# A change to a kernel

A Trainium2 kernel in raw Bass. Each change is traced through the code before it is run; then its result is given, and at the end why.

## The inputs

From the reference program:

~~~python
kernel_name = 'mk_adaln_d2_jaxref_r8_752c05'
~~~

The reference program's inputs, by name, type and shape:

~~~text
L0_attn_x: float32 [8, 512, 128]
L0_attn_in_proj_w: float32 [772, 128]
L0_attn_conv_w: float32 [512, 4]
L0_attn_conv_b: float32 [512]
L0_attn_dt_bias: float32 [4]
L0_attn_A_log: float32 [4]
L0_attn_D: float32 [4]
L0_attn_norm_w: float32 [256]
L0_attn_out_proj_w: float32 [128, 256]
L0_ffn_gate_w: float32 [8, 128]
L0_ffn_W1: float32 [8, 128, 128]
L0_ffn_b1: float32 [8, 128]
L0_ffn_W2: float32 [8, 128, 128]
L0_ffn_b2: float32 [8, 128]
L0_c: float32 [8, 128]
L0_wmod: float32 [128, 768]
L1_attn_Wq: float32 [128, 128]
L1_attn_bq: float32 [128]
L1_attn_Wk: float32 [128, 128]
L1_attn_bk: float32 [128]
L1_attn_Wv: float32 [128, 128]
L1_attn_bv: float32 [128]
L1_attn_Wo: float32 [128, 128]
L1_attn_bo: float32 [128]
L1_ffn_Wr: float32 [8, 128]
L1_ffn_br: float32 [8]
L1_ffn_W1: float32 [8, 512, 128]
L1_ffn_b1: float32 [8, 512]
L1_ffn_W2: float32 [8, 128, 512]
L1_ffn_b2: float32 [8, 128]
L1_ffn_gamma: float32 [128]
L1_ffn_beta: float32 [128]
L1_c: float32 [8, 128]
L1_wmod: float32 [128, 768]
~~~

## The kernel

This version passes the check below. Parts that the changes do not touch are left out, as marked.

~~~python
from contextlib import ExitStack
import concourse.bass as bass
from concourse import mybir
P = 128
F32 = mybir.dt.float32
F32R = mybir.dt.float32r
I32 = mybir.dt.int32
U32 = mybir.dt.uint32
ALU = mybir.AluOpType
ACT = mybir.ActivationFunctionType
AX = mybir.AxisListType
NB = 8
SEQ = 512
NC = SEQ // P
NT = NB * NC
D = 128
DI = 256
NH = 4
HD = DI // NH
NTAP = 4
NE = 8
FF = 512
NG = FF // P
EPS = 1e-5
CAP = int(1.25 * NB * SEQ / NE)
NTOK = NB * SEQ
REGION = NTOK + P
TILES = 2 * NTOK // P + NE
ROW = D + 4
class Chip:
    def __init__(self, nc, a, ctx):
        self.nc, self.a, self.ctx = nc, a, ctx
        self.bank = [ctx.enter_context(nc.psum_tensor(f"bank{i}", [P, 512], F32)) for i in range(8)]
        self.S = {}
        self.base = {}
        self.retired = []
        sb = lambda name, shape, dt=F32: ctx.enter_context(nc.sbuf_tensor(name, shape, dt))
# ... lines 38 to 52 left out
        self.queue = nc.dram_tensor("queue", (NE * REGION + NE * P, ROW), F32).ap()
        self.results = nc.dram_tensor("results", (2 * NTOK + 2 * NE * P, D), F32).ap()
# ... lines 55 to 60 left out
    def expert_weights(self, ctx):
        sb = lambda name, shape: ctx.enter_context(self.nc.sbuf_tensor(name, shape, F32))
        self.w1 = sb("w1", [P, NE, FF])
        self.w2 = sb("w2", [P, NE, NG, D])
        self.b1 = sb("b1", [P, NE, FF])
        self.b2 = sb("b2", [P, NE, D])
        self.gamma, self.beta = sb("gamma", [P, D]), sb("beta", [P, D])
        self.gg, self.gb = sb("gg", [P, NB, D]), sb("gb", [P, NB, D])
        self.starts, self.tile_rows, self.pad_at = sb("starts", [P, NE]), sb("tile_rows", [P, TILES]), sb("pad_at", [P, 1])
        self.pad_rows = sb("pad_rows", [P, 2 * NE, ROW])
    def sems(self, names, counting_on=()):
        for n in names:
            self.S[n] = self.ctx.enter_context(self.nc.semaphore(n))
        for n in counting_on:
            old, stands_at = self.retired.pop(0) if self.retired else (None, 0)
            self.S[n] = self.S[old] if old else self.ctx.enter_context(self.nc.semaphore(n))
            self.base[n] = stands_at
    def wait(self, e, name, n):
        if not isinstance(n, int) or n > 0:
            e.wait_ge(self.S[name], n + self.base[name] if name in self.base else n)
    def alone(self, e, s):
        if not isinstance(s, int):
            e.nop(nofuse=True)
def bc3(ap, n, m):
    return ap.rearrange("p (h o) -> p h o", o=1).broadcast_to([P, n, m])
def conditioning(nc, k, a, ctx, spare):
    x, ident, ones, mod, rows0, gate_rows = k.x, k.ident, k.ones, k.mod, k.rows0, k.gate_rows
    bank, S = k.bank, k.S
    k.sems(("c_in", "x_in", "aw_in", "c_tanh", "c_dve", "c_mm", "c_mod", "c_gate", "c_row_mm", "c_ev_a", "c_ev_d", "c_set"))
    sb = lambda name, shape, dt=F32: ctx.enter_context(nc.sbuf_tensor(name, shape, dt))
# ... lines 91 to 93 left out
    W = 2 * 6 * D
# ... lines 95 to 98 left out
    def start_sp(sp):
        for dst, key in ((cT[:], "cT"), (wmod, "wmod"), (pick, "pick"), (ident[:], "ident")):
            sp.dma_start(dst, a[key]).then_inc(S["c_in"], 16)
        sp.dma_start(x[:], a["x"].rearrange("b (c p) d -> p (b c) d", p=P)).then_inc(S["x_in"], 16)
        for dst, key in ((k.attn_w, "attn_w"), (k.attn_b, "attn_b"), (k.bv, "bv"), (k.bo, "bo"), (k.wr, "wr"), (k.br, "br"), (k.iota, "iota")):
            sp.dma_start(dst[:], a[key]).then_inc(S["aw_in"], 16)
    def start_pool(pool):
        nc.gpsimd.memset(k.half_neg[:], -0.5)
        nc.gpsimd.memset(k.eps[:], EPS)
        nc.gpsimd.memset(ones[:], 1.0).then_inc(S["c_set"], 1)
        pool.wait_ge(S["c_set"], 1)
    def start_act(act):
        ac = nc.scalar
# ... lines 112 to 114 left out
        for h in range(4):
            ac.activation(mrow[:, h // 2, 3 * (h % 2):3 * (h % 2) + 3, :].rearrange("b k d -> b (k d)"), bank[1 + h][0:NB, 0:3 * D],
                          ACT.Copy).then_inc(S["c_mod"], 1)
        for b in range(NB):
            act.wait_ge(S["c_row_mm"], 2 * b + 2)
            src = bank[2 + 2 * (b % 3)]
            ac.activation(gate_rows[:, 1, b, :], src[:, 0:D], ACT.Copy)
            ac.activation(k.moe_rows[:, b].rearrange("p k d -> p (k d)"), src[:, D:3 * D], ACT.Copy)
            ac.activation(gate_rows[:, 2, b, :], src[:, 3 * D:4 * D], ACT.Copy).then_inc(S["c_ev_a"], 1)
    def start_dve(dve):
        v = nc.vector
        n = [0]
        def step(ins):
            n[0] += 1
            ins.then_inc(S["c_dve"], 1)
            dve.wait_ge(S["c_dve"], n[0])
        dve.wait_ge(S["c_in"], 64)
        dve.wait_ge(S["c_tanh"], 1)
        step(v.tensor_scalar(cT[:], cT[:], 0.5, None, ALU.mult))
        step(v.scalar_tensor_tensor(out=cu[:], in0=cu[:], scalar=1.0, in1=cT[:], op0=ALU.add, op1=ALU.mult))
        dve.wait_ge(S["c_mod"], 4)
        gates = mrow[:, :, 2::3, :]
        step(v.tensor_scalar(sign, gates, 0.0, 2.0, ALU.is_ge, ALU.mult))
        step(v.tensor_scalar(size, gates, -1.0, None, ALU.mult))
        step(v.tensor_tensor(size, size, gates, ALU.max))
        step(v.tensor_scalar(size, size, 0.25, None, ALU.max))
        step(v.scalar_tensor_tensor(out=gates, in0=sign, scalar=1.0, in1=size, op0=ALU.subtract, op1=ALU.mult))
        step(v.tensor_scalar(mrow[:, :, 1::3, :], mrow[:, :, 1::3, :], 1.0, None, ALU.add))
        v.tensor_copy(mod[:].rearrange("p l k b -> p (l k b)"), bank[0][:, 0:12 * NB]).then_inc(S["c_gate"], 1)
        dve.wait_ge(S["c_gate"], 1)
        for l in range(2):
            for i in (1, 4):
                step(v.tensor_scalar(mod[:, l, i, :], mod[:, l, i, :], 1.0, None, ALU.add))
        for b in range(NB):
            dve.wait_ge(S["c_row_mm"], 2 * b + 1)
            src = bank[1 + 2 * (b % 3)]
            v.tensor_copy(rows0[:, b].rearrange("p k d -> p (k d)"), src[:, 0:3 * D])
            v.tensor_copy(gate_rows[:, 0, b, :], src[:, 3 * D:4 * D]).then_inc(S["c_ev_d"], 1)
    def start_pe(pe):
        t_ = nc.tensor
# ... lines 155 to 165 left out
        for b in range(NB):
# ... lines 167 to 170 left out
            t_.matmul(lo[:, 0:3 * D], pick[:, b, :], mrow[:, 0, 0:3, :].rearrange("b k d -> b (k d)"), start=True, stop=True)
            t_.matmul(lo[:, 3 * D:4 * D], pick[:, b, :], mrow[:, 0, 5, :], start=True, stop=True).then_inc(S["c_row_mm"], 1)
            t_.matmul(hi[:], pick[:, b, :], mrow[:, 1, 2:6, :].rearrange("b k d -> b (k d)"), start=True, stop=True).then_inc(S["c_row_mm"], 1)
    return start_sp, start_pool, start_act, start_dve, start_pe
def mixer(nc, chip, a):
    x, h_all, ident, mod, ones, lg, ix, rows0, bank, S = (
        chip.x, chip.h_all, chip.ident, chip.mod, chip.ones, chip.lg, chip.ix, chip.rows0, chip.bank, chip.S)
    half_neg, eps, wait, alone = chip.half_neg[:, 0:1], chip.eps[:, 0:1], chip.wait, chip.alone
    with ExitStack() as ctx:
        def sb(name, shape, dt=F32):
            return ctx.enter_context(nc.sbuf_tensor(name, shape, dt))
# ... lines 182 to 215 left out
        zs = sb("zs", [P, 2, NC, DI])
# ... lines 217 to 219 left out
        cum = sb("cum", [P, 2, NC * NH]); tot = sb("tot", [P, 2, NC * NH])
        xc = sb("xc", [P, 2, 4, P])
        xb = sb("xb", [P, 2, 3 * P])
        lt = sb("lt", [P, 2, 4 * P]); mt = sb("mt", [P, 2, 4 * P])
        xdt = sb("xdt", [P, 2, DI]); xdw = sb("xdw", [P, 2, DI]); xd = sb("xd", [P, 2, DI])
        state = sb("state", [P, DI]); state_d = sb("state_d", [P, DI])
        y1 = sb("y1", [P, DI]); y2 = sb("y2", [P, DI]); y3 = sb("y3", [P, DI])
        yz = sb("yz", [P, 2, DI]); ysq = sb("ysq", [P, DI]); ss = sb("ss", [P, 2, 1]); sse = sb("sse", [P, 2, 1]); rr = sb("rr", [P, 2, 1])
# ... lines 228 to 241 left out
        DVE_SETUP, POOL_SETUP = 3, 29
        FIRST, LAST = -9, NT + 3
        def slots(e, body):
            for s in range(FIRST, NC):
                body(s, s // NC, s % NC, lambda lag: 0 <= s - lag < NT)
            with e.Fori(1, NB - 3) as b:
                for c in range(NC):
                    body(b * NC + c, b, c, lambda lag: True)
            for s in range((NB - 3) * NC, LAST):
                body(s, s // NC, s % NC, lambda lag: 0 <= s - lag < NT)
        def slot_begins(e, s):
            for name in ("pe_slot", "act_slot", "dve_slot", "pool_slot"):
                wait(e, name, s - 2 - FIRST + 1)
        def hv(ap):
            return ap.rearrange("p (h o) -> p h o", h=NH)
        def bc3(ap, n, m):
            return ap.rearrange("p (h o) -> p h o", o=1).broadcast_to([P, n, m])
        @block.sync
        def _(sp):
            start_sp(sp)
            for dst, key in ((wstage[:, 0, :], "w_xbc"), (cwb, "conv_w"), (wz[:], "w_zdt"), (conv_b[:], "conv_b"), (dt_b[:], "dt_b"),
                             (a_log[:], "a_log"), (d_bc[:], "d_bc"), (norm_w[:], "norm_w"), (wo[:], "w_out"),
                             (gw[:], "gate_w"), (ident4[:], "ident4"), (sel[:], "sel"), (sel127[:], "sel127")):
                sp.dma_start(dst, a[key]).then_inc(S["w_in"], 16)
            sp.wait_ge(S["w_in"], 16 * 13)
            sp.wait_ge(S["aw_in"], 16 * 7)
        @block.gpsimd
        def _(pool):
# ... lines 270 to 272 left out
            def step(ins):
                n[0] += 1
                ins.then_inc(S["set_pool"], 1)
                pool.wait_ge(S["set_pool"], n[0])
# ... lines 277 to 294 left out
            def body(s, b, c, has):
# ... lines 296 to 302 left out
                if has(1):
                    cs = (c - 1) % 4
                    if cs in (1, 2):
                        wait(pool, "s_state", s - 1)
                        alone(pool, s)
                        q = b % 2
                        g.tensor_tensor(hv(state_d[:]), hv(state[:]),
                                        bc3(tot[:, q, cs * NH:cs * NH + NH], NH, HD), ALU.mult).then_inc(S["s_sd"], 1)
                    else:
                        pool.drain().then_inc(S["s_sd"], 1)
                if has(0):
                    p, q = c % 2, b % 2
                    wait(pool, "s_xb", s + 1)
                    wait(pool, "s_smm", s - 1)
                    wait(pool, "s_y3", s - 1)
                    g.tensor_tensor(xd[:, p, :], xb[:, p, 0:DI], d_bc[:], ALU.mult).then_inc(S["s_xd"], 1)
                    g.tensor_tensor(hv(xdt[:, p, :]), hv(xb[:, p, 0:DI]), bc3(dt[:, q, c * NH:c * NH + NH], NH, HD),
                                    ALU.mult).then_inc(S["s_xdt"], 1)
                    wait(pool, "s_xdt", s + 1)
                    wait(pool, "s_lt", s + 1)
                    g.tensor_tensor(hv(xdw[:, p, :]), hv(xdt[:, p, :]),
                                    lt[:, p, :].rearrange("p (h i) -> p h i", h=NH)[:, :, P - 1:P].broadcast_to([P, NH, HD]),
                                    ALU.mult).then_inc(S["s_xdw"], 1)
                if has(-9):
                    wait(pool, "ln1_xn", t + 1)
# ... lines 328 to 350 left out
                if has(3):
# ... lines 352 to 358 left out
                    g.tensor_copy(lg[:, t3, :], lgc[:, p, :])
                pool.drain().then_inc(S["pool_slot"], 1)
            slots(pool, body)
        @block.scalar
        def _(act):
# ... lines 364 to 368 left out
            def body(s, b, c, has):
# ... lines 370 to 382 left out
                    ac.activation(ct[:, q1, c, :], bank[1][:], ACT.Tanh, scale=0.5, bias=hconv_b[:, c:c + 1]).then_inc(S["f_t"], 1)
                tr = [has(-8), has(2), has(3)]
                if any(tr):
                    wait(act, "t_mm", s - FIRST + 1)
                if tr[0] and c == 0:
                    wait(act, "h_split", b + 2)
                if has(0):
                    wait(act, "s_tr", s + 1)
                    wait(act, "s_smm", s - 1)
                    ac.activation(xb[:, c % 2, :], bank[2][:, 0:3 * P], ACT.Copy).then_inc(S["s_xb"], 1)
                if tr[1]:
                    ac.activation(yt[:, c % 2, :], bank[7][:, P:P + DI], ACT.Copy).then_inc(S["t_y"], 1)
                if tr[0]:
                    ac.activation(h_new[:, c * P:c * P + P], bank[7][:, 0:P], ACT.Identity,
                                  scale=mod[:, 0, 1, bass.ds(b + 2, 1)], bias=mod[:, 0, 0, bass.ds(b + 2, 1)]).then_inc(S["h_staged"], 1)
                if tr[0] and c == 3:
                    wait(act, "h_staged", s + 9)
                    ac.activation(h_hi[:, 3:3 + SEQ], h_new[:], ACT.Copy).then_inc(S["h_split_hi"], 1)
                if tr[2]:
                    bb = b if c == 3 else b - 1
                    ac.activation(hc[:, (c + 1) % 2, :], bank[7][:, 3 * P:4 * P], ACT.Identity,
                                  scale=mod[:, 0, 4, bass.ds(bb, 1)], bias=mod[:, 0, 3, bass.ds(bb, 1)]).then_inc(S["t_h2"], 1)
                if has(-4) and c < 2:
                    k = 2 * c + 1
                    wait(act, "z_s", (b + 1) * 4 + k - 1)
                    wait(act, "z_mm", (b + 1) * 4 + k + 1)
                    ac.activation(zu[:, 1, :], bank[0][:, 0:DI], ACT.Copy, scale=0.5)
                    ac.activation(zt[:, 1, :], bank[0][:, 0:DI], ACT.Tanh, scale=0.5).then_inc(S["z_act"], 1)
                if has(-4) and c == 2:
# ... lines 412 to 419 left out
                if has(1):
                    wait(act, "s_yz", s)
                    wait(act, "s_ss", s - 1)
                    ac.activation(ysq[:], yz[:, (c + 1) % 2, :], ACT.Square, scale=1.0 / 16, accum_out=ss[:, (c + 1) % 2, :]).then_inc(S["s_ss"], 1)
                act.drain().then_inc(S["act_slot"], 1)
            slots(act, body)
        @block.vector
        def _(dve):
            start_dve(dve)
            dve.wait_ge(S["x_in"], 16)
            dve.wait_ge(S["c_ev_d"], NB)
            dve.wait_ge(S["c_row_mm"], 2 * NB)
            dve.wait_ge(S["c_row_mm"], 2 * NB)
            dve.wait_ge(S["c_row_mm"], 2 * NB)
            dve.wait_ge(S["c_row_mm"], 2 * NB)
            dve.wait_ge(S["c_row_mm"], 2 * NB)
            dve.wait_ge(S["c_dve"], 12)
            v = nc.vector
            n = [0]
            def step(ins):
                n[0] += 1
                ins.then_inc(S["set_dve"], 1)
                dve.wait_ge(S["set_dve"], n[0])
# ... lines 443 to 448 left out
            def count(n):
                return min(n, NT) if isinstance(n, int) else n
            def y_count(b, c):
                return 3 * b + c - 1 if c else 3 * b
            def body(s, b, c, has):
# ... lines 454 to 458 left out
                if has(-9):
                    v.bn_stats(st1[:, pn, :], x[:, s + 9, :]).then_inc(S["ln1_stats"], 1)
                wait(dve, "ln1_stats", count(s + 10))
                if has(0):
                    wait(dve, "f_t", b * 4 + 4)
                    wait(dve, "s_ymm", s - 1)
                    v.scalar_tensor_tensor(out=xc[:, p], in0=ct[:, b % 2, :, c * P:c * P + P], scalar=1.0,
                                           in1=cv[:, b % 2, :, c * P:c * P + P], op0=ALU.add, op1=ALU.mult).then_inc(S["s_xc"], 1)
                if has(-9):
                    v.bn_aggr(mv1[:, pn, :], st1[:, pn, :]).then_inc(S["ln1_mv"], 1)
                def z(i):
                    k = 2 * c + i
                    wait(dve, "z_act", (b + 1) * 4 + k + 1)
                    wait(dve, "s_yz", s - 1)
                    v.tensor_tensor(dtr[:, k * NH:k * NH + NH], bank[0][:, DI:DI + NH], dt_b[:], ALU.add).then_inc(S["z_dt"], 1)
                    v.scalar_tensor_tensor(out=zs[:, q1, k, :], in0=zt[:, i, :], scalar=1.0, in1=zu[:, i, :],
                                           op0=ALU.add, op1=ALU.mult).then_inc(S["z_s"], 1)
                if has(-4) and c < 2:
                    z(0)
                if has(-4) and c == 3:
                    wait(dve, "d_tr", b + 2)
                    alone(dve, s)
                    v.tensor_copy(da_t[:, q1, 1:P], bank[4][0:16, 257:384]).then_inc(S["d_tz"], 1)
                    v.tensor_tensor_scan(cum_t[:], bank[4][0:16, 256:384], zero16[:], 1.0, ALU.mult, ALU.add).then_inc(S["d_scan"], 1)
                if has(0):
                    wait(dve, "s_bc", s + 1)
                    v.tensor_tensor_scan(lt[:, p, :], bank[3][:], ident4[:], 0.0, ALU.mult, ALU.add).then_inc(S["s_lt"], 1)
                if has(-9):
                    wait(dve, "t_mm", s - 1 - FIRST + 1)
                    wait(dve, "ln1_rs", s + 10)
                    v.tensor_scalar(xn1[:, pn, :], x[:, s + 9, :], mv1[:, pn, 0:1], rs1[:, pn, :], ALU.subtract, ALU.mult).then_inc(S["ln1_xn"], 1)
                if has(0):
                    wait(dve, "s_lt", s + 1)
                    wait(dve, "s_g", s + 1)
                    wait(dve, "s_ymm", s - 1)
                    v.tensor_tensor(mt[:, p, :].rearrange("p (h i) -> p h i", h=NH), lt[:, p, :].rearrange("p (h i) -> p h i", h=NH),
                                    bank[6][:, DI:DI + P].rearrange("p (o i) -> p o i", o=1).broadcast_to([P, NH, P]),
                                    ALU.mult).then_inc(S["s_mt"], 1)
                if has(-8) and c == 3:
                    wait(dve, "h_split_hi", b + 3)
# ... lines 499 to 502 left out
                if has(-4) and c == 3:
                    wait(dve, "d_tr2", b + 2)
                    alone(dve, s)
                    v.tensor_copy(cum[:, q1, :], bank[4][:, 384:400]).then_inc(S["d_cum"], 1)
                if has(2):
                    wait(dve, "o_mm", s - 1)
                    wait(dve, "s_rr", s - 1)
                    v.scalar_tensor_tensor(out=x[:, s - 2, :], in0=bank[4][:, 0:P], scalar=rr[:, p, :], in1=x[:, s - 2, :],
                                           op0=ALU.mult, op1=ALU.add).then_inc(S["o_x"], 1)
                if has(1):
                    wait(dve, "s_smm", s)
                    wait(dve, "s_yz", s - 1)
                    wait(dve, "s_xd", s)
                    if cs:
                        alone(dve, s)
                        v.tensor_tensor(hv(y1[:]), hv(bank[5][:, DI:2 * DI]), bc3(cum[:, qs, cs * NH:cs * NH + NH], NH, HD), ALU.mult).then_inc(S["s_y1"], 1)
                    else:
                        v.tensor_tensor(y3[:], bank[5][:, 0:DI], xd[:, pn, :], ALU.add).then_inc(S["s_y3"], 1)
                wait(dve, "o_x", count(s - 1))
                if has(2):
                    alone(dve, s)
                    v.bn_stats(st2[:, p, :], x[:, s - 2, :]).then_inc(S["ln2_stats"], 1)
                if has(1):
                    wait(dve, "s_sd", s)
                    if cs in (1, 2):
                        v.tensor_tensor(state[:], state_d[:], bank[6][:, 0:DI], ALU.add).then_inc(S["s_state"], 1)
                    elif cs == 0:
                        wait(dve, "s_y3", s)
                        v.tensor_copy(state[:], bank[6][:, 0:DI]).then_inc(S["s_state"], 1)
                    if cs:
                        wait(dve, "s_y1", y_count(b, c))
                        v.tensor_tensor(y2[:], y1[:], bank[5][:, 0:DI], ALU.add).then_inc(S["s_y2"], 1)
                if has(-4) and c == 2:
                    wait(dve, "d_ln", b + 2)
                    v.scalar_tensor_tensor(out=dt[:, q1, :], in0=dtr[:], scalar=0.0, in1=dtl[:], op0=ALU.max, op1=ALU.add).then_inc(S["d_dt"], 1)
                wait(dve, "ln2_stats", count(s - 1))
                if has(2):
                    alone(dve, s)
                    v.bn_aggr(mv2[:, p, :], st2[:, p, :]).then_inc(S["ln2_mv"], 1)
                if has(1) and cs:
                    wait(dve, "s_y2", y_count(b, c))
                    v.tensor_tensor(y3[:], y2[:], xd[:, pn, :], ALU.add).then_inc(S["s_y3"], 1)
                if has(-4) and c == 3:
                    wait(dve, "d_mm", b + 2)
                    alone(dve, s)
                    v.tensor_copy(tot[:, q1, :], bank[4][:, 400:416]).then_inc(S["d_tot"], 1)
                if has(3):
                    wait(dve, "r_mm", s - 2)
                    v.tensor_copy(lgc[:, pn, :], bank[4][:, P:P + NE]).then_inc(S["r_lg"], 1)
                wait(dve, "r_lg", count(s - 2))
                if has(-4) and c == 2:
                    wait(dve, "d_dt", b + 2)
                    alone(dve, s)
                    v.tensor_tensor(dax[:], dt[:, q1, :], a_neg[:], ALU.mult).then_inc(S["d_dta"], 1)
                if has(1):
                    wait(dve, "s_y3", s)
                    wait(dve, "t_mm", s - 1 - FIRST + 1)
                    if isinstance(s, int):
                        v.tensor_tensor(yz[:, pn, :], y3[:], zs[:, qs, cs, :], ALU.mult).then_inc(S["s_yz"], 1)
                    else:
                        alone(dve, s)
                        v.tensor_tensor(yz[:, pn, :], y3[:], zs[:, qs, cs, :], ALU.mult).then_inc(S["s_yz"], 1)
                if has(3):
                    v.max(mx[:, pn, :], lgc[:, pn, :]).then_inc(S["r_mx"], 1)
                wait(dve, "r_mx", count(s - 2))
                wait(dve, "ln2_rs", count(s - 1))
                wait(dve, "t_mm", s - 1 - FIRST + 1)
                if has(2):
                    v.tensor_scalar(xn2[:, p, :], x[:, s - 2, :], mv2[:, p, 0:1], rs2[:, p, :], ALU.subtract, ALU.mult).then_inc(S["ln2_xn"], 1)
                if has(3):
                    v.max_index(mi[:, pn, :], mx[:, pn, :], lgc[:, pn, :]).then_inc(S["r_mi"], 1)
                if has(3):
                    wait(dve, "r_mi", s - 2)
                    v.tensor_copy(ix[:, s - 3, :], mi[:, pn, 0:2])
                if has(1) and cs == 3:
                    dve.drain().then_inc(S["s_state"], 1)
                dve.drain().then_inc(S["dve_slot"], 1)
            slots(dve, body)
        @block.tensor
        def _(pe):
            start_pe(pe)
            pe.wait_ge(S["c_ev_d"], NB)
# ... lines 585 to 588 left out
            def split3(dst, l_hi, l_lo, r_hi, r_lo, first, last):
                t_.matmul(dst, l_hi, r_hi, start=first, stop=False)
                t_.matmul(dst, l_lo, r_hi, start=False, stop=False)
                return t_.matmul(dst, l_hi, r_lo, start=False, stop=last)
            def body(s, b, c, has):
                slot_begins(pe, s)
                p, pn = c % 2, (c + 1) % 2
                q, q1 = b % 2, (b + 1) % 2
                def z(i):
                    k = 2 * c + i
                    wait(pe, "z_dt", (b + 1) * 4 + k)
                    split3(bank[0][:, 0:DI + NH], h_hi[:, 3 + k * P:3 + k * P + P], h_lo[:, 3 + k * P:3 + k * P + P],
                           wz_hi[:], wz_lo[:], True, True).then_inc(S["z_mm"], 1)
                if has(-4) and c == 0:
                    wait(pe, "h_split", b + 2)
                if has(-4) and c < 2:
                    z(0)
                if has(-4):
                    wait(pe, "f_t", s + 4)
                    for k in range(NTAP):
# ... lines 609 to 611 left out
                if has(-8) or has(2) or has(3):
                    for name, n in (("h_staged", s + 8), ("t_y", s - 2), ("t_h2", s - 3)):
                        wait(pe, name, min(n, NT) if isinstance(n, int) else n)
                    if has(2):
                        wait(pe, "s_yz", s - 1)
                        for k in range(2):
                            mm = t_.transpose(bank[7][:, P + k * P:2 * P + k * P], yz[:, p, k * P:k * P + P], ident[:])
# ... lines 619 to 621 left out
                    if has(-8):
                        wait(pe, "ln1_xn", s + 9)
                        mm = t_.transpose(bank[7][:, 0:P], xn1[:, p, :], ident[:])
                    mm.then_inc(S["t_mm"], 1)
                else:
                    pe.drain().then_inc(S["t_mm"], 1)
                if has(-4) and c == 3:
                    wait(pe, "d_da", b + 2)
# ... lines 630 to 632 left out
                if has(0):
                    wait(pe, "s_xc", s + 1)
                    wait(pe, "s_xb", s)
                    wait(pe, "s_lt", s)
                    wait(pe, "d_tz", b + 1)
                    for k in range(3):
                        mm = t_.transpose(bank[2][:, k * P:k * P + P], xc[:, p, k, :], ident[:])
                    mm.then_inc(S["s_tr"], 1)
                    for h in range(NH):
                        mm = t_.matmul(bank[3][:, h * P:h * P + P], sel[:, (c * NH + h) * P:(c * NH + h + 1) * P], da_t[:, q, :],
                                       start=True, stop=True)
                    mm.then_inc(S["s_bc"], 1)
                    wait(pe, "s_mt", s)
                    wait(pe, "s_state", s - 1)
                    t_.matmul(bank[6][:, DI:DI + P], xc[:, p, 2, :], xc[:, p, 3, :], start=True, stop=True).then_inc(S["s_g"], 1)
                if has(-4) and c < 2:
                    z(1)
                if has(-4) and c == 3:
                    wait(pe, "d_scan", b + 2)
                    alone(pe, s)
# ... lines 653 to 655 left out
                    wait(pe, "r_lg", s - 4 + 1)
                    if has(-4) and c == 3:
                        wait(pe, "d_cum", b + 2)
                    for k in range(2):
                        mm = t_.matmul(bank[4][:, 0:P], yt[:, p, k * P:k * P + P], wo8[:, b - 1 if c < 2 else b, k, :], start=(k == 0), stop=(k == 1))
                    mm.then_inc(S["o_mm"], 1)
                if has(1):
                    cs = (c - 1) % 4
                    wait(pe, "s_mt", s)
                    wait(pe, "s_xdt", s)
                    wait(pe, "s_y3", s - 1)
                    for h in range(NH):
                        mm = t_.matmul(bank[5][:, h * HD:h * HD + HD], mt[:, pn, h * P:h * P + P], xdt[:, pn, h * HD:h * HD + HD],
                                       start=True, stop=True)
                    if cs:
                        wait(pe, "s_state", s - 1)
                        mm = t_.matmul(bank[5][:, DI:2 * DI], xc[:, pn, 3, :], state[:], start=True, stop=True)
                    mm.then_inc(S["s_ymm"], 1)
                    if cs < 3:
                        wait(pe, "s_xdw", s)
                        if has(0):
                            wait(pe, "s_mt", s + 1)
                        t_.matmul(bank[6][:, 0:DI], xb[:, pn, DI:DI + P], xdw[:, pn, :], start=True, stop=True).then_inc(S["s_smm"], 1)
                    else:
                        pe.drain().then_inc(S["s_smm"], 1)
                if has(-4) and c == 3:
                    wait(pe, "d_cum", b + 2)
                    if has(2):
                        wait(pe, "o_x", s - 2 + 1)
                    t_.matmul(bank[4][:, 400:416], sel127[:], cum[:, q1, :], start=True, stop=True).then_inc(S["d_mm"], 1)
                if has(3):
                    wait(pe, "t_h2", s - 3 + 1)
                    wait(pe, "r_lg", s - 3)
                    wait(pe, "o_x", s - 2 + 1 if has(2) else s - 3 + 1)
                    if has(-4) and c == 3:
                        wait(pe, "d_tot", b + 2)
                    t_.matmul(bank[4][:, P:P + NE], hc[:, pn, :], gw[:], start=True, stop=True).then_inc(S["r_mm"], 1)
                pe.drain().then_inc(S["pe_slot"], 1)
            slots(pe, body)
    chip.retired = [(n, NT) for n in (
# ... lines 696 to 699 left out
def l0_experts(nc, k, a):
    x, h_all, ones, lg, ix, bank, S = k.x, k.h_all, k.ones, k.lg, k.ix, k.bank, k.S
    wait, alone = k.wait, k.alone
    k.sems(("g_step", "g_cnt", "g_flag", "g_in", "g_sh", "g_exp", "g_comb", "g_hmm", "g_hev", "g_ymm", "g_acc", "g_gated", "g_x"))
    with ExitStack() as ctx:
        sb = lambda name, shape, dt=F32: ctx.enter_context(nc.sbuf_tensor(name, shape, dt))
# ... lines 706 to 711 left out
        def any_expert_kept(e):
            e.wait_ge(S["g_flag"], 1)
            return e.value_load(flag[0:1, 0:1], min_val=0, max_val=1) != 0
        @block.vector
        def _(dve):
            v = nc.vector
            n = [0]
            def step(ins):
                n[0] += 1
                ins.then_inc(S["g_step"], 1)
                dve.wait_ge(S["g_step"], n[0])
# ... lines 723 to 731 left out
            with dve.If(any_expert_kept(dve)):
                step(v.tensor_reduce(peak[:], lg[:], AX.X, ALU.max))
                v.tensor_tensor(ex[:], lg[:], bc3(peak[:], NT, NE), ALU.subtract).then_inc(S["g_sh"], 1)
                dve.wait_ge(S["g_exp"], 1)
                step(v.tensor_reduce(total[:], ex[:], AX.X, ALU.add))
# ... lines 737 to 759 left out
        def _(sp):
            with sp.If(any_expert_kept(sp)):
                for dst, key in ((w1, "g_w1"), (w2, "g_w2"), (b1, "g_b1"), (b2, "g_b2")):
                    sp.dma_start(dst[:], a[key]).then_inc(S["g_in"], 16)
                sp.wait_ge(S["g_in"], 64)
# ... lines 765 to 768 left out
                def sequence(b):
                    wait(pool, "g_acc", (b + 1) * NE * NC)
                    wait(pool, "g_x", b)
                    alone(pool, b)
                    for c in range(NC):
                        ins = g.tensor_tensor(gated[:, c, :], acc[:, 0, c, :], k.gate_rows[:, 0, b, :], ALU.mult)
                    ins.then_inc(S["g_gated"], 1)
                    wait(pool, "g_gated", b + 1)
                    alone(pool, b)
                    g.tensor_tensor(x[:, bass.ds(b * NC, NC), :], x[:, bass.ds(b * NC, NC), :], gated[:], ALU.add).then_inc(S["g_x"], 1)
# ... lines 779 to 788 left out
                def sequence(b):
                    for e in range(NE):
                        wait(act, "g_hmm", b * NE + e + 1)
                        alone(act, b)
                        ac.activation(ht[:, e % 2, :], bank[e % 2][:], ACT.Relu, bias=b1[:, e:e + 1]).then_inc(S["g_hev"], 1)
# ... lines 794 to 803 left out
                def hidden(b, e):
                    wait(pe, "g_hev", b * NE + e)
                    t_.matmul(bank[e % 2][:], w1[:, e, :], h_all[:, b, :], start=True, stop=True).then_inc(S["g_hmm"], 1)
                def sequence(b):
                    hidden(b, 0)
                    for e in range(NE):
                        wait(pe, "g_hev", b * NE + e + 1)
                        wait(pe, "g_acc", (b * NE + e) * NC)
                        for c in range(NC):
                            y = bank[4 + e % 2][:, c * P:c * P + P]
                            t_.matmul(y, ht[:, e % 2, c * P:c * P + P], w2[:, e, :], start=True, stop=False)
                            mm = t_.matmul(y, ones[0:1, :], b2[:, e, :], start=False, stop=True)
                        mm.then_inc(S["g_ymm"], 1)
                        if e + 1 < NE:
                            hidden(b, e + 1)
# ... lines 819 to 821 left out
def attention(nc, k, a):
    x, h_all, ident, mod, lg, bank, S = k.x, k.h_all, k.ident, k.mod, k.lg, k.bank, k.S
    wait, alone = k.wait, k.alone
# ... lines 825 to 829 left out
    with ExitStack() as ctx:
        sb = lambda name, shape, dt=F32: ctx.enter_context(nc.sbuf_tensor(name, shape, dt))
# ... lines 832 to 850 left out
        def run(e, body):
            body(-1, True, False, False, False)
            body(0, True, True, False, False)
            body(1, True, True, True, False)
            body(2, True, True, True, True)
            with e.Fori(3, NB - 1) as s:
                body(s, True, True, True, True)
            body(NB - 1, False, True, True, True)
            body(NB, False, False, True, True)
            body(NB + 1, False, False, False, True)
        def rows(s):
            return bass.ds(s * NC, NC)
        @block.sync
        def _(sp):
            for dst, key in ((dest[:], "dest"), (tri[:], "tri"), (k.filled[:], "queue_starts")):
                sp.dma_start(dst, a[key]).then_inc(S["l_in"], 16)
            sp.wait_ge(S["l_in"], 48)
            for dst, key in ((k.gamma, "gamma"), (k.beta, "beta"), (k.pad_rows, "pad_rows"), (k.starts, "queue_starts"), (k.tile_rows, "tile_rows"), (k.pad_at, "pad_at"),
                             (k.w1, "w1"), (k.b1, "b1"), (k.w2, "w2"), (k.b2, "b2")):
                sp.dma_start(dst[:], a[key]).then_inc(S["l_in"], 16)
            sp.wait_ge(S["l_in"], 16 * 13)
            sp.dma_start(k.queue[NE * REGION:, :].rearrange("(e p) r -> p e r", p=P), k.pad_rows[:, NE:, :]).then_inc(S["l_in"], 16)
            sp.wait_ge(S["l_in"], 16 * 14)
# ... lines 874 to 923 left out
        def _(act):
            ac = nc.scalar
            act.wait_ge(S["a_set"], 1)
            def body(s, A, B, C, Q):
# ... lines 928 to 930 left out
                if C:
                    wait(act, "ot_mm", s)
                    ac.activation(oT[:], bank[0][:], ACT.Copy).then_inc(S["ot_ev"], 1)
                if B:
                    wait(act, "q_mm", s + 1)
# ... lines 936 to 938 left out
                if Q:
                    wait(act, "b_row", s - 1)
                    alone(act, s)
                    ac.activation(row[:, :, 1, 0:D], row[:, :, 0, 0:D], ACT.Copy)
                    ac.activation(h4_rows[:, rows(s - 2), :], row[:, :, 0, 0:D], ACT.Copy).then_inc(S["b_rows"], 1)
                for c in range(NC):
                    if B:
# ... lines 946 to 959 left out
        def _(dve):
# ... lines 961 to 964 left out
            def body(s, A, B, C, Q):
# ... lines 966 to 1010 left out
                if B:
                    for c in range(NC):
                        wait(dve, "p_t", NC * s + c + 1)
                        v.tensor_copy(pt[:, :, c * P:c * P + P], bank[7 if c % 2 == 0 else 3][:].rearrange("p (k q) -> p k q", k=NC)).then_inc(S["p_ev"], 1)
                    wait(dve, "op_x", NC * s)
                    alone(dve, s)
# ... lines 1017 to 1019 left out
                    def step(ins):
                        n[0] = n[0] + 1
                        ins.then_inc(S["q_step"], 1)
                        wait(dve, "q_step", n[0])
# ... lines 1024 to 1137 left out
def l1_experts(nc, k, a, out):
    x, ident, bank, S, filled, w1, w2, b1, b2 = k.x, k.ident, k.bank, k.S, k.filled, k.w1, k.w2, k.b1, k.b2
    wait, alone = k.wait, k.alone
    UN = 8
# ... lines 1142 to 1146 left out
    with ExitStack() as ctx:
        sb = lambda name, shape, dt=F32: ctx.enter_context(nc.sbuf_tensor(name, shape, dt))
# ... lines 1149 to 1158 left out
        def rounds(e, body):
            for s in range(-2, UN):
                body(s, s % UN, s // UN, lambda lag: 0 <= s - lag < TILES)
            with e.Fori(1, TILES // UN - 1) as i:
                for c in range(UN):
                    body(i * UN + c, c, i, lambda lag: True)
            for s in range(TILES - UN, TILES + 1):
                body(s, s % UN, s // UN, lambda lag: 0 <= s - lag < TILES)
        def expert(e, t):
            at = tile_e[0:1, t:t + 1] if isinstance(t, int) else tile_e[0:1, bass.ds(t, 1)]
            return e.value_load(at, min_val=0, max_val=NE - 1)
# ... lines 1170 to 1174 left out
            def load(t, c, rnd):
                wait(sp, f"y_out{c}", 16 * rnd)
                at = tile_at[0:1, t:t + 1] if isinstance(t, int) else tile_at[0:1, bass.ds(t, 1)]
                r = sp.value_load(at, min_val=0, max_val=(NE * REGION + NE * P) - P)
                sp.dma_start(xg[:, c, :], k.queue[bass.ds(r, P), :]).then_inc(S[f"tile_in{c}"], 16)
# ... lines 1180 to 1188 left out
            def bring(b, par, rnd):
                wait(sp, "s_2", NC * (b - 1))
                for i in range(2):
                    sp.dma_start(yy[:, par, i], rv[:, i, bass.ds(b * NC, NC), :]).then_inc(S[f"y_in{par}"], 16)
            def send(b):
                wait(sp, "f_x2", b + 1)
                sp.dma_start(ov[:, bass.ds(b * NC, NC), :], x[:, bass.ds(b * NC, NC), :]).then_inc(S["e_out"], 16)
# ... lines 1196 to 1227 left out
            def scale(i, par):
                b = 2 * i + par
                wait(pool, "f_mv", NC * (b + 1))
                wait(pool, "f_rs", b)
                wait(pool, "f_n", b - 1)
                g.tensor_tensor(ve[:], mv[:, par].rearrange("p c t -> p (c t)")[:, 1::2], k.eps[:], ALU.add).then_inc(S["f_ve"], 1)
                wait(pool, "f_ve", b + 1)
                g.tensor_tensor(rs[:, par, :], ve[:], k.half_neg[:], ALU.pow).then_inc(S["f_rs"], 1)
            def join(i, par):
                b = 2 * i + par
                wait(pool, "f_n", b + 1)
                wait(pool, "f_x2", b)
                alone(pool, i)
                g.tensor_tensor(ng[:], nn[:], gg[:, b, :].rearrange("p (o d) -> p o d", o=1).broadcast_to([P, NC, D]), ALU.mult).then_inc(S["f_g"], 1)
                wait(pool, "f_g", b + 1)
                alone(pool, i)
                g.tensor_tensor(x[:, bass.ds(b * NC, NC), :], x[:, bass.ds(b * NC, NC), :], ng[:], ALU.add).then_inc(S["f_x2"], 1)
# ... lines 1245 to 1256 left out
            def tile(s, c, i, has):
                p = c % 2
                if has(-2):
                    wait(act, "x_t", s + 3)
                    wait(act, "h_mm", s + 1)
                    ac.activation(xt[:, p, :], bank[p][:, 0:P], ACT.Copy).then_inc(S["x_ev"], 1)
                if has(0):
                    wait(act, "ht_mm", s + 1)
                    wait(act, "y_mm", s - 1)
                    ac.activation(ht[:, p, :], bank[4 + p][:], ACT.Relu).then_inc(S["ht_ev"], 1)
# ... lines 1267 to 1271 left out
            def step(ins):
                n[0] += 1
                ins.then_inc(S["e_step"], 1)
                dve.wait_ge(S["e_step"], n[0])
# ... lines 1276 to 1330 left out
            def norm(i, par):
                b = 2 * i + par
                wait(dve, "f_rs", b + 1)
                wait(dve, "f_g", b)
                for c in range(NC):
                    ins = v.tensor_scalar(nn[:, c, :], tgt[:, par, c, :], mv[:, par, c, 0:1], rs[:, par, c:c + 1], ALU.subtract, ALU.mult)
                ins.then_inc(S["f_n"], 1)
# ... lines 1338 to 1376 left out
def build_program(nc, a, out):
    with ExitStack() as ctx:
        k = Chip(nc, a, ctx)
        mixer(nc, k, a)
        l0_experts(nc, k, a)
        with ExitStack() as weights:
            k.expert_weights(weights)
            attention(nc, k, a)
            l1_experts(nc, k, a, out)
def _layouts(i):
# ... lines 1387 to 1402 left out
    return {
# ... lines 1404 to 1411 left out
        "a_log": rep(np.tile(i["L0_attn_A_log"], NC)),
# ... lines 1413 to 1416 left out
        "ident": eye, "ident4": f(np.tile(eye, (1, NC))), "sel": f(sel.reshape(16, 16 * P)), "sel127": sel127,
# ... lines 1418 to 1435 left out
def kernel(**inputs):
# ... lines 1437 to 1442 left out
    for name, v in _layouts({n: _np.asarray(v) for n, v in inputs.items()}).items():
        arrays["in_" + name] = v
        args[name] = nc.dram_tensor("in_" + name, v.shape, _mybir.dt.from_np(v.dtype), kind="ExternalInput").ap()
    out = nc.dram_tensor("out_x", (NB, SEQ, D), F32, kind="ExternalOutput").ap()
# ... lines 1447 to 1450 left out
~~~

## The check

Each version is built for the chip and then run in the instruction-level simulator with its race detector on. The run must end, and the outputs must be finite and agree with the reference within bounds. A version can fail by a data race, a semaphore race, a deadlock, NaN or inf, wrong values, a read of memory that it has not written, or a refusal by the build. The simulator fills memory that was never written with NaN and refuses most reads of bytes that still belong to an earlier tile. The race detector takes semaphore waits and drains, with what follows from them, as order. Queue order serves between TensorE's matmuls and transposes, except in the row-tile case below; on another engine it does not order a compute instruction's write after an earlier compute instruction's read, whatever the distance. It also counts as data races, when nothing orders them, two engines on one PSUM bank and 32-partition quadrant, reads included; two matmuls from different row tiles of one tiling mode into one bank and quadrant; and two Pool instructions in which different Q7 cores both read or both write the same 16 partitions, the cores being counted from each operand's start partition. A wait on an engine's compute instruction covers its earlier compute instructions. Most reads of SBUF or PSUM bytes last written under another tensor's name are refused, padding included.

## Change 1, to the kernel above

~~~diff
--- before.py
+++ after.py
@@ -386,10 +386,6 @@
                     wait(act, "t_mm", s - FIRST + 1)
                 if tr[0] and c == 0:
                     wait(act, "h_split", b + 2)
-                if has(0):
-                    wait(act, "s_tr", s + 1)
-                    wait(act, "s_smm", s - 1)
-                    ac.activation(xb[:, c % 2, :], bank[2][:, 0:3 * P], ACT.Copy).then_inc(S["s_xb"], 1)
                 if tr[1]:
                     ac.activation(yt[:, c % 2, :], bank[7][:, P:P + DI], ACT.Copy).then_inc(S["t_y"], 1)
                 if tr[0]:
@@ -402,6 +398,10 @@
                     bb = b if c == 3 else b - 1
                     ac.activation(hc[:, (c + 1) % 2, :], bank[7][:, 3 * P:4 * P], ACT.Identity,
                                   scale=mod[:, 0, 4, bass.ds(bb, 1)], bias=mod[:, 0, 3, bass.ds(bb, 1)]).then_inc(S["t_h2"], 1)
+                if has(0):
+                    wait(act, "s_tr", s + 1)
+                    wait(act, "s_smm", s - 1)
+                    ac.activation(xb[:, c % 2, :], bank[2][:, 0:3 * P], ACT.Copy).then_inc(S["s_xb"], 1)
                 if has(-4) and c < 2:
                     k = 2 * c + 1
                     wait(act, "z_s", (b + 1) * 4 + k - 1)
@@ -428,6 +428,8 @@
             start_dve(dve)
             dve.wait_ge(S["x_in"], 16)
             dve.wait_ge(S["c_ev_d"], NB)
+            dve.wait_ge(S["c_row_mm"], 2 * NB)
+            dve.wait_ge(S["c_row_mm"], 2 * NB)
             dve.wait_ge(S["c_row_mm"], 2 * NB)
             dve.wait_ge(S["c_row_mm"], 2 * NB)
             dve.wait_ge(S["c_row_mm"], 2 * NB)
@@ -599,6 +601,23 @@
                     wait(pe, "z_dt", (b + 1) * 4 + k)
                     split3(bank[0][:, 0:DI + NH], h_hi[:, 3 + k * P:3 + k * P + P], h_lo[:, 3 + k * P:3 + k * P + P],
                            wz_hi[:], wz_lo[:], True, True).then_inc(S["z_mm"], 1)
+                if has(1):
+                    cs = (c - 1) % 4
+                    wait(pe, "s_mt", s)
+                    wait(pe, "s_xdt", s)
+                    wait(pe, "s_y3", s - 1)
+                    for h in range(NH):
+                        mm = t_.matmul(bank[5][:, h * HD:h * HD + HD], mt[:, pn, h * P:h * P + P], xdt[:, pn, h * HD:h * HD + HD],
+                                       start=True, stop=True)
+                    if cs:
+                        wait(pe, "s_state", s - 1)
+                        mm = t_.matmul(bank[5][:, DI:2 * DI], xc[:, pn, 3, :], state[:], start=True, stop=True)
+                    mm.then_inc(S["s_ymm"], 1)
+                    if cs < 3:
+                        wait(pe, "s_xdw", s)
+                        t_.matmul(bank[6][:, 0:DI], xb[:, pn, DI:DI + P], xdw[:, pn, :], start=True, stop=True).then_inc(S["s_smm"], 1)
+                    else:
+                        pe.drain().then_inc(S["s_smm"], 1)
                 if has(-4) and c == 0:
                     wait(pe, "h_split", b + 2)
                 if has(-4) and c < 2:
@@ -643,7 +662,7 @@
                                        start=True, stop=True)
                     mm.then_inc(S["s_bc"], 1)
                     wait(pe, "s_mt", s)
-                    wait(pe, "s_state", s - 1)
+                    wait(pe, "s_state", s)
                     t_.matmul(bank[6][:, DI:DI + P], xc[:, p, 2, :], xc[:, p, 3, :], start=True, stop=True).then_inc(S["s_g"], 1)
                 if has(-4) and c < 2:
                     z(1)
@@ -659,25 +678,6 @@
                     for k in range(2):
                         mm = t_.matmul(bank[4][:, 0:P], yt[:, p, k * P:k * P + P], wo8[:, b - 1 if c < 2 else b, k, :], start=(k == 0), stop=(k == 1))
                     mm.then_inc(S["o_mm"], 1)
-                if has(1):
-                    cs = (c - 1) % 4
-                    wait(pe, "s_mt", s)
-                    wait(pe, "s_xdt", s)
-                    wait(pe, "s_y3", s - 1)
-                    for h in range(NH):
-                        mm = t_.matmul(bank[5][:, h * HD:h * HD + HD], mt[:, pn, h * P:h * P + P], xdt[:, pn, h * HD:h * HD + HD],
-                                       start=True, stop=True)
-                    if cs:
-                        wait(pe, "s_state", s - 1)
-                        mm = t_.matmul(bank[5][:, DI:2 * DI], xc[:, pn, 3, :], state[:], start=True, stop=True)
-                    mm.then_inc(S["s_ymm"], 1)
-                    if cs < 3:
-                        wait(pe, "s_xdw", s)
-                        if has(0):
-                            wait(pe, "s_mt", s + 1)
-                        t_.matmul(bank[6][:, 0:DI], xb[:, pn, DI:DI + P], xdw[:, pn, :], start=True, stop=True).then_inc(S["s_smm"], 1)
-                    else:
-                        pe.drain().then_inc(S["s_smm"], 1)
                 if has(-4) and c == 3:
                     wait(pe, "d_cum", b + 2)
                     if has(2):
~~~

### Trace

1. The diff, hunk by hunk.
   - ACT body: the `xb` copy (reads bank 2, waits `s_tr` and `s_smm`, increments `s_xb`) moves from before `yt`/`h_new`/`hc` to after them.
   - DVE preamble: two more `dve.wait_ge(S["c_row_mm"], 2 * NB)`.
   - PE body, first half: the `has(1)` block (bank 5, bank 6[0:DI], `s_ymm`, `s_smm`) now sits right after the definition of `z`, and its inner `if has(0): wait(pe, "s_mt", s + 1)` is gone.
   - PE `has(0)` block: the wait before the `s_g` matmul becomes `wait(pe, "s_state", s)`, where it was `s - 1`.
   - PE body, second half: the old position of the `has(1)` block is removed.

2. ACT move. At s=0, c=0, `tr[0]` is true, so `h_new` and its wait `t_mm >= 10` come before `s_tr >= 1`. PE issues the `t_mm` transposes of slot 0 before the three `s_tr` transposes, so ACT waits in the order in which PE produces. The copy still waits for `s_tr` itself before reading bank 2, and PE's next writes to bank 2 still wait `s_xb >= s`. Does a consumer need `s_xb` before `t_y` or `t_h2`? Pool waits `s_xb >= s+1` in slot s, and PE waits `s_xb >= s`. PE's transpose block of slot s asks `t_y >= s-2` and `t_h2 >= s-3`, which are earlier ACT slots. No loop arises here.

3. DVE preamble. The same condition was already awaited five times and the value only grows, so two repeats change nothing.

4. PE `has(1)` block, first trip s=1, c=1, cs=0. It waits `s_mt >= 1`, `s_xdt >= 1` and `s_y3 >= 0`. `s_mt` 1 comes from DVE slot 0, which needs `s_g >= 1` from PE slot 0. In PE slot 0 the wait is `s_state` with n=0, which `wait` skips, so `s_g` reaches 1. `s_xdt` 1 follows `s_xb` 1 in Pool slot 0, and `s_xdw` 1 follows `s_lt` 1. So PE gets through the block, writing bank 5[0:DI] and bank 6[0:DI], with `s_ymm`=1 and `s_smm`=1.

5. Does that early bank 6 write collide? The only earlier reader of bank 6 in the scan is the `mt` multiply of DVE slot 0, and `s_mt >= 1` covers it. Bank 5 has no earlier reader among the printed scan lines. The writes are ordered.

6. The removed `s_mt >= s+1` kept the state matmul behind DVE's read of bank 6 in the same slot. With the state matmul now earlier, the opposite hazard appears: `s_g` of slot s writes bank 6 while DVE reads bank 6[0:DI] for `state`. The PSUM page of the Trainium skill makes bank × quadrant, not the address, the unit of collision. The new `wait(pe, "s_state", s)` covers that hazard. The question is whether it can be met.

7. Count `s_state`. The printed increments are all under DVE `has(1)`: the add for cs 1 and 2, `tensor_copy(state...)` for cs 0, and the closing drain for cs 3. That is one per slot from slot 1, so the value s is reached only in DVE slot s. The base agrees: `wait(pe, "s_state", s - 1)` before reading `state[:]` in slot s means the update of slot s-1.

8. Run slot 1 on PE: transposes, `s_bc`, `s_mt >= 1` (met), then `s_state >= 1`. Only after that is the `s_g` matmul issued, taking `s_g` from 1 to 2.

9. Run slot 1 on DVE, in printed order: `xc`, `lt`, `xn1`, then in `has(0)` `wait(dve, "s_g", s + 1)`, which is `s_g >= 2`. The `mt` multiply follows. Only later, in `has(1)`, do `wait(dve, "s_sd", s)` and `v.tensor_copy(state[:], bank[6][:, 0:DI]).then_inc(S["s_state"], 1)` come. The diff did not move either DVE block.

10. So DVE slot 1 stands at `s_g >= 2`, while PE stands at `s_state >= 1` in front of the instruction that would give it. Can another increment free either one? `s_g` has a single printed increment, on that PE matmul; `s_state` has only the DVE ones. Setup lines of DVE, Pool and PE are partly left out, but an initial increment would shift the count that the base waits rely on. The cycle closes, and it would recur in every slot from 1 on in which `has(0)` holds.

11. Ranking. Slots up to 0 are changed only by the harmless ACT reorder, and slot 1 up to the stall is ordered by steps 4 and 5, so no race precedes it. The forecast is a deadlock between PE at `s_state` and DVE at `s_g` in slot 1, on every schedule.

Verdict before the run: it deadlocks (chance of passing: 3 in 100).

### Result

The version deadlocked.

~~~text
DeadlockException: Deadlock detected!
simulate(): machine quiescent with 25 timeline(s) still parked — deadlock:
  core 0 I-1294: parked on SemWait { wait: SyncWait { sync_type: semaphore, id: 133, ant_name: Some("z_mm"), wait_mode: sem_ge_imm, wait_value: Some(8), wait_reg: None }, receive_overhead_ns: 8 }
  core 0 I-2096: parked on SemWait { wait: SyncWait { sync_type: semaphore, id: 152, ant_name: Some("s_g"), wait_mode: sem_ge_imm, wait_value: Some(2), wait_reg: None }, receive_overhead_ns: 7 }
  core 0 I-313: parked on SemWait { wait: SyncWait { sync_type: semaphore, id: 168, ant_name: Some("s_ss"), wait_mode: sem_ge_imm, wait_value: Some(1), wait_reg: None }, receive_overhead_ns: 35 }
[cut]
~~~

## Trying a fix

Step 10 found it: the message, cut after three entries, parks a wait for `s_g` at 2, DVE's in slot 1. The faulty line is `wait(pe, "s_state", s)`. Step 6's hazard is absent: DVE passes `s_g >= s + 1` before reading `state`, so `s - 1` suffices.

~~~diff
--- before.py
+++ after.py
@@ -663,5 +663,5 @@
                     mm.then_inc(S["s_bc"], 1)
                     wait(pe, "s_mt", s)
-                    wait(pe, "s_state", s)
+                    wait(pe, "s_state", s - 1)
                     t_.matmul(bank[6][:, DI:DI + P], xc[:, p, 2, :], xc[:, p, 3, :], start=True, stop=True).then_inc(S["s_g"], 1)
                 if has(-4) and c < 2:
~~~

PE can issue `s_g` after the state update of slot s-1, and DVE reads bank 6 for slot s only after that matmul. The early state matmul stays behind `s_mt >= s` and, for nonzero `cs`, `s_state >= s - 1`; at `cs` 0 the previous slot wrote and read no state product. Its other inputs come from slot s-1. The remaining risk is a wait in a left-out line that relied on the old place of `s_ymm` or `s_smm`; it seems small. Chance of passing: 89 in 100.

The patched version passed the check.

The run confirms that lowering the one raised count ends the deadlock and that the check finds no second fault behind it; the patched version was not run on a chip. It cures the fault: PE no longer asks for a later update than its matmul needs. It gives up only that count and keeps both moves. Deleting the wait would likely serve too, since the moved block already waits `s_state` at `s - 1` for nonzero `cs`.

## Why change 1 failed

The deciding rule comes from the code: each queue stops at an unmet wait, so a wait may not ask for an increment that stands behind its own result.

Before the change, PE asked only for the previous slot's update, and `wait(pe, "s_mt", s + 1)` put the bank 6 state matmul after DVE's read.

The same program would hang a chip (not run); the Trainium skill's hang page lists unsatisfiable semaphore waits as a cause.

The trace in hindsight. The forecast was right, and steps 8 to 10 decided it. Step 6 went wrong in taking the raised count as needed: DVE's state read of slot s already follows its wait for `s_g` of slot s, and the read of slot s-1 is covered by `s - 1`. The patched version passed with that count. Step 10 leaned on left-out setup lines and noted it; the parked `s_g` wait settles that no hidden increment releases DVE. Step 5's ordering of bank 5 and bank 6 is borne out by the same pass.

To carry over. When a wait's count is raised from the previous slot to the current one, find the increment that reaches it and check that the incrementing engine does not first wait, directly or through another engine, for something issued behind the raised wait. Check too whether that engine's own wait already orders the hazard.
